# A change to a kernel

A Trainium2 kernel in Tile for eight cores. Each change is traced through the code before it is run; then its result is given, and at the end why.

## The inputs

From the reference program:

~~~python
kernel_name = 'mk_decoder_postln_d1_seqx_r4_14c534'
~~~

The reference program's inputs, by name, type and shape, before any split over the cores:

~~~text
x: bfloat16 [4, 512, 256]
ctx_1024: bfloat16 [4, 512, 256]
L0_attn_Wq: bfloat16 [256, 128]
L0_attn_Wk: bfloat16 [256, 128]
L0_attn_Wg1: bfloat16 [256, 16]
L0_attn_Wg2: bfloat16 [16, 128]
L0_attn_Wv: bfloat16 [256, 256]
L0_attn_Wg: bfloat16 [256, 256]
L0_attn_bg: bfloat16 [256]
L0_attn_Wo: bfloat16 [256, 256]
L0_xattn_W_q: bfloat16 [256, 256]
L0_xattn_W_k: bfloat16 [256, 256]
L0_xattn_W_v: bfloat16 [256, 256]
L0_xattn_W_o: bfloat16 [256, 256]
L0_xattn_b_o: bfloat16 [256]
L0_ffn_W_r: bfloat16 [256, 256]
L0_ffn_W_k: bfloat16 [256, 256]
L0_ffn_W_v: bfloat16 [256, 256]
L0_ffn_mu_r: bfloat16 [256]
L0_ffn_mu_k: bfloat16 [256]
~~~

## The kernel

This version passes the check below.

~~~python
import numpy as np
import concourse.bass as bass
import concourse.tile as tile
from concourse import mybir
from concourse.libnrt import PhysicalAddress, get_dma_mask_from_physical, logical_to_physical_core_id
BF = mybir.dt.bfloat16
F32 = mybir.dt.float32
ACTF = mybir.ActivationFunctionType
ALU = mybir.AluOpType
AX = mybir.AxisListType
GROUPS = [list(range(8))]
def input_shard_spec():
    b = (("core_a", "core_b"), None, None)
    return {"x": b, "ctx_1024": b}
def _consts():
    p = np.arange(128)
    ident = np.eye(128)
    ones = np.ones((128, 128))
    ones128 = np.full((128, 128), 1.0 / 128.0)
    later = (p[:, None] > p[None, :]).astype(np.float64)
    ind = (p[:, None] // 8 == np.arange(16)[None, :]).astype(np.float64)
    bd = (p[:, None] // 8 == np.arange(256)[None, :] // 16).astype(np.float64)
    return np.concatenate([ident, ones, ones128, later, ind, bd], axis=1)
def _np_bf16(a):
    import ml_dtypes
    return np.ascontiguousarray(a).astype(ml_dtypes.bfloat16)
def kernel(tc: tile.TileContext, ins: dict, outs: list) -> None:
    nc = tc.nc
    out = outs[0]
    cst_d = nc.inline_tensor(_np_bf16(_consts()), name="cst_tab")
    qm = (np.arange(128)[:, None] // 16 == np.arange(8)[None, :]).astype(np.float64)
    qmask_d = nc.inline_tensor(_np_bf16(np.repeat(qm[:, :, None], 128, axis=2)), name="qmask_tab")
    core = np.zeros((8, 128, 1))
    core[1::2] = 1.0
    core_d = nc.inline_tensor(core.astype(np.float32), name="core_tab")
    from contextlib import ExitStack
    V, A, G = nc.vector, nc.scalar, nc.gpsimd
    mm = nc.tensor.matmul
    with ExitStack() as es:
        sb = es.enter_context(tc.sbuf_pool(name="sb", bufs=1))
        ps2 = es.enter_context(tc.psum_pool(name="ps2", bufs=2))
        ps = es.enter_context(tc.psum_pool(name="ps", bufs=3))
        psa = es.enter_context(tc.psum_pool(name="psa", bufs=1))
        def S(shape, dt, name):
            return sb.tile(shape, dt, name=name)
        def P2(shape, name, dt=F32):
            return ps2.tile(shape, dt, name=name, tag="big")
        def P1(shape, name, dt=F32):
            return ps.tile(shape, dt, name=name, tag="one")
        def PA(shape, name, dt=F32):
            return psa.tile(shape, dt, name=name, tag="av")
        es.enter_context(tc.manual_schedule())
        todo = []
        def at(t, fn, *a):
            todo.append((t, len(todo), fn, a))
        epsc = S([128, 1], F32, "epsc")
        eps8 = S([128, 1], F32, "eps8")
        c40 = S([128, 1], F32, "c40")
        zero = S([128, 128], BF, "zero")
        wg1 = S([128, 2, 128], BF, "wg1")
        wg2 = S([128, 128], BF, "wg2")
        recv = S([128, 2], BF, "recv")
        every = [S([128, 8, 256], BF, f"every{T}") for T in range(2)]
        V.memset(wg1[:], 0.0)
        V.memset(wg2[:], 0.0)
        V.memset(epsc[:], 1e-5)
        V.memset(eps8[:], 8e-5)
        V.memset(c40[:], 40.0)
        V.memset(zero[:], 0.0)
        V.memset(recv[:], 0.0)
        x_d, c_d = ins["x"], ins["ctx_1024"]
        cst = S([128, 784], BF, "cst")
        xo = S([128, 2, 256], BF, "xo")
        xp = S([128, 2, 256], BF, "xp")
        ctx = S([128, 4, 256], BF, "ctx")
        flag = S([128, 1], F32, "flag")
        def wload(eng, name, cols, key):
            t = S([128, 2, cols], BF, name)
            eng.dma_start(out=t[:], in_=ins[key][:, :].rearrange("(n p) c -> p n c", p=128))
            return t
        def bload(eng, name, key):
            t = S([128, 256], BF, name)
            eng.dma_start(out=t[:], in_=ins[key][None, :].to_broadcast((128, 256)))
            return t
        wv = wload(nc.scalar, "wv", 256, "L0_attn_Wv")
        nc.scalar.dma_start(out=cst[:, 0:128], in_=cst_d[:, 0:128])
        nc.scalar.dma_start(out=wg1[:, :, 0:16], in_=ins["L0_attn_Wg1"][:, :].rearrange("(n p) c -> p n c", p=128))
        nc.scalar.dma_start(out=wg2[0:16, :], in_=ins["L0_attn_Wg2"][:, :])
        nc.scalar.preload_act_table_set("natural_log_exp_and_others")
        pid = nc.sync.partition_id()
        half = pid % 2
        nc.sync.dma_start(out=xo[:], in_=x_d[0, bass.ds(half * 256, 256), :].rearrange("(n p) c -> p n c", p=128))
        nc.sync.dma_start(out=xp[:], in_=x_d[0, 0:256, :].rearrange("(n p) c -> p n c", p=128))
        wk = wload(nc.sync, "wk", 128, "L0_attn_Wk")
        wq = wload(nc.sync, "wq", 128, "L0_attn_Wq")
        nc.sync.dma_start(out=flag[:], in_=core_d[bass.ds(pid, 1), :, :].rearrange("a p c -> p (a c)"))
        wg = wload(nc.sync, "wg", 256, "L0_attn_Wg")
        bg = bload(nc.sync, "bg", "L0_attn_bg")
        nc.sync.dma_start(out=ctx[:], in_=c_d[0].rearrange("(n p) c -> p n c", p=128))
        xwk = wload(nc.sync, "xwk", 256, "L0_xattn_W_k")
        xwv = wload(nc.sync, "xwv", 256, "L0_xattn_W_v")
        wo = wload(nc.sync, "wo", 256, "L0_attn_Wo")
        xwq = wload(nc.sync, "xwq", 256, "L0_xattn_W_q")
        bo = bload(nc.sync, "bo", "L0_xattn_b_o")
        xwo = wload(nc.sync, "xwo", 256, "L0_xattn_W_o")
        fwr = wload(nc.sync, "fwr", 256, "L0_ffn_W_r")
        fwk = wload(nc.sync, "fwk", 256, "L0_ffn_W_k")
        fwv = wload(nc.sync, "fwv", 256, "L0_ffn_W_v")
        mu = S([128, 2, 2], BF, "mu")
        qmask = S([128, 8, 128], BF, "qmask")
        nc.gpsimd.dma_start(out=cst[:, 128:784], in_=cst_d[:, 128:784])
        with nc.allow_non_contiguous_dma(reason="256 two-byte values each"):
            nc.gpsimd.dma_start(out=mu[:, 0, :], in_=ins["L0_ffn_mu_r"].rearrange("(n p) -> p n", p=128))
            nc.gpsimd.dma_start(out=mu[:, 1, :], in_=ins["L0_ffn_mu_k"].rearrange("(n p) -> p n", p=128))
        nc.gpsimd.dma_start(out=qmask[:], in_=qmask_d[:, :, :])
        ident = cst[:, 0:128]
        ones = cst[:, 128:256]
        ones128 = cst[:, 256:384]
        later = cst[:, 384:512]
        ind = cst[:, 512:528]
        bdm = cst[:, 528:784]
        va = S([128, 4, 16, 17], BF, "va")
        G.memset(va[:, :, :, 16:17], 1.0)
        def transpose(dst, src):
            nc.tensor.transpose(dst, src, ident)
        psum = {}
        def tsl(T):
            return slice(T * 128, (T + 1) * 128)
        def transposes(src, j, name):
            pt = psum[name] = P1([128, 2, 256], name, BF)
            for i in range(2):
                for c in range(2):
                    transpose(pt[:, c, i * 128 : (i + 1) * 128], src[:, j + i, c * 128 : (c + 1) * 128])
        wvc = S([128, 2, 256], BF, "wvc")
        wvm = S([128, 32], F32, "wvm")
        wvr = S([128, 2, 16, 16, 8], BF, "wvr")
        def head_means():
            V.tensor_reduce(wvm[:], wv[:].rearrange("p c (h v) -> p (c h) v", v=16), AX.X, ALU.add)
            V.tensor_scalar(wvm[:], wvm[:], 1.0 / 16.0, None, ALU.mult)
        def centre(c):
            V.tensor_tensor(
                wvc[:, c, :].rearrange("p (h v) -> p h v", v=16),
                wv[:, c, :].rearrange("p (h v) -> p h v", v=16),
                wvm[:, 16 * c : 16 * c + 16].unsqueeze(2).to_broadcast((128, 16, 16)),
                ALU.subtract,
            )
        def replicate(eng, c, b):
            eng.tensor_copy(
                out=wvr[:, c, 8 * b : 8 * b + 8],
                in_=wvc[:, c, :].rearrange("p (h v) -> p v h", v=16)[:, 8 * b : 8 * b + 8, :].unsqueeze(3).to_broadcast((128, 8, 16, 8)),
            )
        wg1T = S([128, 256], BF, "wg1T")
        wgg = S([128, 2, 128], BF, "wgg")
        def g1t():
            p = psum["g1"] = P1([128, 256], "g1p", BF)
            for c in range(2):
                transpose(p[:, c * 128 : (c + 1) * 128], wg1[:, c, :])
        def g12():
            p = psum["g12"] = P1([128, 2, 128], "ggp")
            for c in range(2):
                mm(p[:, c, :], lhsT=wg1T[:, c * 128 : (c + 1) * 128], rhs=wg2[:], start=True, stop=True)
        xoT = S([128, 2, 256], BF, "xoT")
        xpT = S([128, 2, 256], BF, "xpT")
        qkT = S([128, 2, 256], BF, "qkT")
        ga = S([128, 2, 128], F32, "ga")
        lown = S([128, 2, 128], F32, "lown")
        g = S([128, 2, 128], F32, "g")
        gz = S([128, 8, 128], F32, "gz")
        def lanes(name, w_, T):
            p = psum[name, T] = P1([128, 128], name)
            for c in range(2):
                mm(p[:], lhsT=w_[:, c, :], rhs=xoT[:, c, tsl(T)], start=c == 0, stop=c == 1)
        def lcopy(name, i, T):
            A.copy(out=qkT[:, i, tsl(T)], in_=psum[name, T][:])
        def gates_a(T):
            A.activation(ga[:, T, :], psum["kg", T][:], ACTF.Abs)
            A.activation(ga[:, T, :], ga[:, T, :], ACTF.Exp, scale=-1.0)
        def gates_b(T):
            A.activation(ga[:, T, :], ga[:, T, :], ACTF.Ln, bias=1.0)
        def gates_c(T):
            V.scalar_tensor_tensor(lown[:, T, :], psum["kg", T][:], 0.0, ga[:, T, :], ALU.min, ALU.subtract)
        def gates_d(T):
            A.activation(g[:, T, :], lown[:, T, :], ACTF.Exp, scale=1.0 / 16.0)
        def gates_rep():
            G.memset(gz[:, :, 0:1], 0.0)
            G.tensor_copy(out=gz[:, :, 1:128], in_=g[:, 1, 1:128].unsqueeze(1).to_broadcast((128, 8, 127)))
        vrs = S([128, 2, 2, 8, 128], BF, "vrs")
        u = S([128, 2, 2, 8, 128], BF, "u")
        st = S([128, 2, 2, 8, 128], BF, "st")
        w = S([128, 2, 2, 8, 128], BF, "w")
        def values(name, T, b, j0=0, n=8):
            vr = psum[name] = P2([128, n, 128], name)
            for j in range(n):
                for c in range(2):
                    mm(vr[:, j, :], lhsT=wvr[:, c, 8 * b + j0 + j].rearrange("p h k -> p (h k)"), rhs=xoT[:, c, tsl(T)], start=c == 0, stop=c == 1)
        def vcopy(name, T, b):
            A.copy(out=vrs[:, T, b], in_=psum[name][:])
        def umul(eng, T, b, j0=0, n=8, name=None):
            src = psum[name][:] if name else vrs[:, T, b, j0 : j0 + n]
            eng.tensor_tensor(u[:, T, b, j0 : j0 + n], src, qkT[:, 0, tsl(T)].unsqueeze(1).to_broadcast((128, n, 128)), ALU.mult)
        def wmul(eng, T, b, j0=0, n=8):
            eng.tensor_tensor(w[:, T, b, j0 : j0 + n], st[:, T, b, j0 : j0 + n], qkT[:, 1, tsl(T)].unsqueeze(1).to_broadcast((128, n, 128)), ALU.mult)
        def scan(T, b, j, n=1):
            V.tensor_tensor_scan(
                st[:, T, b, j : j + n, :].rearrange("p j f -> p (j f)"),
                g[:, T, :] if n == 1 else gz[:, 0:n, :].rearrange("p j f -> p (j f)"),
                u[:, T, b, j : j + n, :].rearrange("p j f -> p (j f)"),
                0.0,
                ALU.mult,
                ALU.add,
            )
        def scans(T, b, j0, j1):
            for j in range(j0, j1):
                scan(T, b, j)
        at(2.6, head_means)
        at(3.5, centre, 0)
        at(3.5, g1t)
        at(3.9, lambda: V.tensor_copy(out=wg1T[:], in_=psum["g1"][:]))
        at(4.0, replicate, G, 0, 0)
        at(4.1, centre, 1)
        at(4.3, g12)
        at(4.45, replicate, V, 1, 0)
        at(4.5, transposes, xo, 0, "xoTp")
        at(5.0, lambda: V.tensor_copy(out=wgg[:], in_=psum["g12"][:]))
        at(5.0, replicate, G, 0, 1)
        at(5.1, transposes, xp, 0, "xpTp")
        at(5.15, lambda: A.copy(out=xoT[:, :, 128:256], in_=psum["xoTp"][:, :, 128:256]))
        at(5.4, lambda: V.tensor_copy(out=xoT[:, :, 0:128], in_=psum["xoTp"][:, :, 0:128]))
        at(5.45, lambda: V.tensor_copy(out=xpT[:], in_=psum["xpTp"][:]))
        at(5.6, lanes, "kg", wgg, 1)
        at(5.7, lanes, "k", wk, 1)
        at(5.8, replicate, V, 1, 1)
        at(5.85, values, "vr10a", 1, 0, 0, 4)
        at(5.9, gates_a, 1)
        at(6.4, lcopy, "k", 0, 1)
        at(6.5, gates_b, 1)
        at(6.9, gates_c, 1)
        at(7.0, umul, V, 1, 0, 0, 4, "vr10a")
        at(7.1, gates_d, 1)
        at(7.3, values, "vr10b", 1, 0, 4, 4)
        at(7.5, gates_rep)
        at(7.8, scans, 1, 0, 0, 4)
        at(8.9, umul, V, 1, 0, 4, 4, "vr10b")
        at(9.7, scans, 1, 0, 4, 8)
        at(8.2, values, "vr11", 1, 1)
        at(9.1, vcopy, "vr11", 1, 1)
        at(10.0, lanes, "q", wq, 1)
        at(10.6, lcopy, "q", 1, 1)
        at(10.4, umul, G, 1, 1, 4, 4)
        at(11.1, umul, V, 1, 1, 0, 4)
        at(11.6, wmul, G, 1, 0)
        at(12.0, scan, 1, 1, 0, 4)
        at(14.0, scan, 1, 1, 4, 4)
        at(15.5, wmul, V, 1, 1)
        tm = [(1, 0), (1, 1), (0, 0)]
        gt = S([128, 3, 128], F32, "gt")
        ltok = S([128, 3, 128], BF, "ltok")
        vt = S([128, 3, 256], BF, "vt")
        er = S([128, 3, 128], F32, "er")
        kt = S([128, 3, 128], BF, "kt")
        dec = S([128, 2, 128], F32, "dec")
        qd = S([128, 3, 128], BF, "qd")
        bds = S([128, 2, 256], BF, "bds")
        def tokens(name, w_, pool):
            p = psum[name] = pool([128, 3, 128], name)
            for i, (a, n) in enumerate(tm):
                for c in range(2):
                    mm(p[:, i, :], lhsT=(xoT, xpT)[a][:, c, tsl(n)], rhs=w_[:, c, :], start=c == 0, stop=c == 1)
        def tvalues(i):
            a, n = tm[i]
            p = psum["vp%d" % i] = P1([128, 256], "vp")
            for c in range(2):
                mm(p[:], lhsT=(xoT, xpT)[a][:, c, tsl(n)], rhs=wvc[:, c, :], start=c == 0, stop=c == 1)
        def tvcopy(i):
            p = psum["vp%d" % i]
            if tm[i][0]:
                A.activation(vt[:, i, :], p[:], ACTF.Copy, scale=flag[:])
            else:
                A.copy(out=vt[:, i, :], in_=p[:])
        def tgates_a():
            A.activation(gt[:], psum["kt"][:], ACTF.Abs)
            A.activation(gt[:], gt[:], ACTF.Exp, scale=-1.0)
            A.activation(gt[:], gt[:], ACTF.Ln, bias=1.0)
        def tgates_b():
            V.scalar_tensor_tensor(ltok[:], psum["kt"][:], 0.0, gt[:], ALU.min, ALU.subtract)
        def suffix():
            rp = psum["rp"] = P1([128, 3, 128], "rp")
            mm(rp[:, 0, :], lhsT=later, rhs=ltok[:, 0, :], start=True, stop=False)
            mm(rp[:, 0, :], lhsT=ones, rhs=ltok[:, 1, :], start=False, stop=True)
            mm(rp[:, 1, :], lhsT=later, rhs=ltok[:, 1, :], start=True, stop=True)
            mm(rp[:, 2, :], lhsT=later, rhs=ltok[:, 2, :], start=True, stop=True)
        def states():
            stp = psum["st"] = P1([128, 2, 256], "stp")
            mm(stp[:, 0, :], lhsT=kt[:, 0, :], rhs=vt[:, 0, :], start=True, stop=False)
            mm(stp[:, 0, :], lhsT=kt[:, 1, :], rhs=vt[:, 1, :], start=False, stop=True)
            mm(stp[:, 1, :], lhsT=kt[:, 2, :], rhs=vt[:, 2, :], start=True, stop=True)
        def decay(T):
            V.tensor_tensor_scan(dec[:, T, :], g[:, T, :], zero[:], 1.0, ALU.mult, ALU.add)
        def qdecay():
            G.tensor_tensor(qd[:, 0:2, :], dec[:], qkT[:, 1, :].rearrange("p (t f) -> p t f", t=2), ALU.mult)
            G.tensor_scalar(qd[:, 2, :], qd[:, 1, :], dec[:, 0, 127:128], None, ALU.mult)
        at(6.9, tokens, "kt", wgg, P1)
        at(7.6, tgates_a)
        at(8.85, tgates_b)
        at(9.2, suffix)
        at(9.6, tokens, "kp", wk, PA)
        at(10.2, lambda: A.activation(er[:], psum["rp"][:], ACTF.Exp, scale=1.0 / 16.0))
        for i in range(3):
            at(10.3 + i * 0.3, tvalues, i)
            at(10.8 + i * 0.4, tvcopy, i)
        at(11.3, lambda: V.tensor_tensor(kt[:], psum["kp"][:], er[:], ALU.mult))
        at(12.2, states)
        at(13.2, lambda: V.tensor_tensor(bds[:], psum["st"][:], bdm.unsqueeze(1).to_broadcast((128, 2, 256)), ALU.mult))
        at(11.3, lanes, "kg", wgg, 0)
        at(11.4, lanes, "k", wk, 0)
        at(11.5, lanes, "q", wq, 0)
        at(11.9, gates_a, 0)
        at(12.3, gates_b, 0)
        at(12.35, lcopy, "k", 0, 0)
        at(12.36, lcopy, "q", 1, 0)
        at(12.7, gates_c, 0)
        at(12.8, gates_d, 0)
        at(13.2, decay, 1)
        at(13.4, decay, 0)
        at(13.7, qdecay)
        at(12.3, values, "vr00", 0, 0)
        at(14.3, vcopy, "vr00", 0, 0)
        at(13.5, values, "vr01", 0, 1)
        at(15.2, vcopy, "vr01", 0, 1)
        at(15.2, umul, G, 0, 0, 0, 4)
        at(16.3, umul, G, 0, 0, 4, 4)
        at(17.4, umul, G, 0, 1)
        ez = S([128, 2, 256], F32, "ez")
        zc = S([128, 2, 256], F32, "zc")
        gate = S([128, 2, 256], F32, "gate")
        def gate_mm(T):
            zp = psum["z"] = P1([128, 256], "zp")
            for c in range(2):
                mm(zp[:], lhsT=xoT[:, c, tsl(T)], rhs=wg[:, c, :], start=c == 0, stop=False)
            mm(zp[:], lhsT=ones128, rhs=bg[:], start=False, stop=True)
        def gate_a(T):
            A.activation(zc[:, T, :], psum["z"][:], ACTF.Relu, bias=c40[:])
            A.activation(ez[:, T, :], zc[:, T, :], ACTF.Exp, scale=-1.0, bias=c40[:])
        def gate_b(T):
            A.activation(ez[:, T, :], ez[:, T, :], ACTF.Ln, bias=1.0)
            A.activation(ez[:, T, :], ez[:, T, :], ACTF.Exp, scale=-1.0)
        def gate_out(T):
            V.scalar_tensor_tensor(gate[:, T, :], zc[:, T, :], 40.0, ez[:, T, :], ALU.subtract, ALU.mult)
        at(12.2, gate_mm, 1)
        at(12.9, gate_a, 1)
        at(13.7, gate_b, 1)
        at(15.45, gate_out, 1)
        at(18.9, gate_mm, 0)
        at(21.0, gate_a, 0)
        at(23.0, gate_b, 0)
        at(24.5, gate_out, 0)
        x2 = S([128, 2, 256], BF, "x2")
        x2T = S([128, 2, 260], BF, "x2T")
        x1s = S([128, 2, 256], BF, "x1s")
        qbds = S([128, 2, 2, 8, 128], BF, "qbds")
        mvs, rss = {}, {}
        def ln_stats(yp, name):
            st6 = S([128, 6], F32, name + "6")
            mvs[name] = S([128, 2], F32, name + "mv")
            V.bn_stats(out=st6[:], in_=yp)
            V.bn_aggr(out=mvs[name][:], in_=st6[:])
        def ln_rs(name):
            rs = rss[name] = S([128, 1], F32, name + "rs")
            A.activation(rs[:], mvs[name][:, 1:2], ACTF.Ln, bias=epsc[:])
            A.activation(rs[:], rs[:], ACTF.Exp, scale=-0.5)
        def ln_out(yp, name, dst):
            V.tensor_scalar(dst, yp, mvs[name][:, 0:1], rss[name][:], ALU.subtract, ALU.mult)
        def transpose_tile(src, name):
            pt = psum[name] = P1([128, 2, 128], name, BF)
            for c in range(2):
                transpose(pt[:, c, :], src[:, c * 128 : (c + 1) * 128])
        sqs = S([128, 2, 256], F32, "sqs")
        ss = S([128, 2, 16], F32, "ss")
        ogs = S([128, 2, 256], F32, "ogs")
        ogn = S([128, 2, 256], BF, "ogn")
        ogT = S([128, 2, 2, 128], BF, "ogT")
        x1T = S([128, 2, 2, 128], BF, "x1T")
        qs = S([128, 2, 2, 128], BF, "qs")
        def o_mm(T):
            op = psum["o%d" % T] = P1([128, 256], "op")
            opv = op[:].rearrange("p (h v) -> p h v", v=16)
            mm(op[:], lhsT=qd[:, T, :], rhs=bds[:, T, :], start=True, stop=False, skip_group_check=True)
            if T == 1:
                mm(op[:], lhsT=qd[:, 2, :], rhs=bds[:, 0, :], start=False, stop=False, skip_group_check=True)
            for b in range(2):
                for j in range(8):
                    mm(opv[:, :, 8 * b + j], lhsT=w[:, T, b, j, :], rhs=ind, start=False, stop=True, skip_group_check=True)
        def o_sq(T):
            op = psum["o%d" % T]
            A.activation(sqs[:, T, :], op[:], ACTF.Square)
        def o_sum(T):
            V.tensor_reduce(ss[:, T, :], sqs[:, T, :].rearrange("p (h v) -> p h v", v=16), AX.X, ALU.add)
            V.tensor_tensor(ogs[:, T, :], psum["o%d" % T][:], gate[:, T, :], ALU.mult)
        def o_rs(T):
            A.activation(ss[:, T, :], ss[:, T, :], ACTF.Ln, scale=1.0 / 16.0, bias=eps8[:])
            A.activation(ss[:, T, :], ss[:, T, :], ACTF.Exp, scale=-0.5)
        def o_norm(T):
            V.tensor_tensor(
                ogn[:, T, :].rearrange("p (h v) -> p h v", v=16),
                ogs[:, T, :].rearrange("p (h v) -> p h v", v=16),
                ss[:, T, :].unsqueeze(2).to_broadcast((128, 16, 16)),
                ALU.mult,
            )
        def y1_mm(T):
            yp = psum["y1%d" % T] = P1([128, 256], "y1")
            mm(yp[:], lhsT=ident, rhs=xo[:, T, :], start=True, stop=False)
            for c in range(2):
                mm(yp[:], lhsT=ogT[:, T, c, :], rhs=wo[:, c, :], start=False, stop=c == 1)
        def q_mm(T):
            qp = psum["q%d" % T] = P1([128, 2, 128], "qp")
            for d in range(2):
                for c in range(2):
                    mm(qp[:, d, :], lhsT=xwq[:, c, d * 128 : (d + 1) * 128], rhs=x1T[:, T, c, :], start=c == 0, stop=c == 1)
        def q_bd(T, d):
            V.tensor_tensor(qbds[:, T, d], qmask[:], qs[:, T, d, :].unsqueeze(1).to_broadcast((128, 8, 128)), ALU.mult)
        def evac(copy, dst, name):
            copy(out=dst, in_=psum[name][:])
        def tail(T, copy, times):
            n = "t%d" % T
            steps = [
                (o_mm, T),
                (o_sq, T),
                (o_sum, T),
                (o_rs, T),
                (o_norm, T),
                (transpose_tile, ogn[:, T, :], n + "og"),
                (evac, copy, ogT[:, T], n + "og"),
                (y1_mm, T),
                (lambda: ln_stats(psum["y1%d" % T][:], n + "l1"),),
                (ln_rs, n + "l1"),
                (lambda: ln_out(psum["y1%d" % T][:], n + "l1", x1s[:, T, :]),),
                (transpose_tile, x1s[:, T, :], n + "x1"),
                (evac, copy, x1T[:, T], n + "x1"),
                (q_mm, T),
                (evac, copy, qs[:, T], "q%d" % T),
                (q_bd, T, 0),
                (q_bd, T, 1),
            ]
            assert len(steps) == len(times)
            for t, (fn, *a) in zip(times, steps):
                at(t, fn, *a)
        tail(1, A.copy, [16.1, 16.7, 17.1, 17.6, 18.0, 18.5, 18.8, 19.1, 19.8, 20.4, 20.9, 21.5, 21.9, 22.2, 22.8, 23.1, 23.7])
        at(16.0, scans, 0, 0, 0, 3)
        at(18.3, scans, 0, 0, 3, 7)
        at(20.2, scan, 0, 0, 7)
        at(20.25, scan, 0, 1, 0)
        at(20.25, wmul, G, 0, 0)
        at(21.3, scans, 0, 1, 1, 6)
        at(24.3, scans, 0, 1, 6, 8)
        at(24.4, wmul, V, 0, 1)
        ctxT = S([128, 2, 512], BF, "ctxT")
        kcT = S([128, 2, 512], BF, "kcT")
        def kc_mm(d):
            p = psum["kc"] = P1([128, 512], "kcp")
            for c in range(2):
                mm(p[:], lhsT=xwk[:, c, d * 128 : (d + 1) * 128], rhs=ctxT[:, c, :], start=c == 0, stop=c == 1)
        def vc_mm(k):
            p = psum["vc%d" % k] = P1([128, 256], "vcp")
            for c in range(2):
                mm(p[:], lhsT=ctxT[:, c, k * 128 : (k + 1) * 128], rhs=xwv[:, c, :], start=c == 0, stop=c == 1)
        def vc_copy(k):
            A.copy(out=va[:, k, :, 0:16], in_=psum["vc%d" % k][:].rearrange("p (h v) -> p h v", v=16))
        for i, j in enumerate((0, 2)):
            at(14.6 + i * 0.1, transposes, ctx, j, "ctxTp%d" % i)
            at(15.9 + i * 0.1, lambda j=j, i=i: A.copy(out=ctxT[:, :, j * 128 : (j + 2) * 128], in_=psum["ctxTp%d" % i][:]))
        for d in range(2):
            at((16.5, 17.5)[d], kc_mm, d)
            at((17.2, 18.2)[d], lambda d=d: A.copy(out=kcT[:, d, :], in_=psum["kc"][:]))
        for k in range(4):
            at((17.9, 18.55, 19.4, 20.3)[k], vc_mm, k)
            at((18.3, 19.2, 19.9, 20.5)[k], vc_copy, k)
        muf = S([128, 2, 2], F32, "muf")
        omu = S([128, 2, 2], F32, "omu")
        wmix = S([128, 2, 2, 2, 256], BF, "wmix")
        wvT = S([128, 2, 256], BF, "wvT")
        fT = S([128, 2, 2, 256], BF, "fT")
        def mu_prep():
            G.tensor_copy(out=muf[:], in_=mu[:])
            G.tensor_scalar(omu[:], muf[:], -1.0, 1.0, ALU.mult, ALU.add)
        def f_tr(i, wf):
            pt = psum["f%d" % i] = P1([128, 2, 256], "fwt", BF)
            for d in range(2):
                for c in range(2):
                    transpose(pt[:, c, d * 128 : (d + 1) * 128], wf[:, d, c * 128 : (c + 1) * 128])
        def f_scale(i):
            for c in range(2):
                G.tensor_scalar(wmix[:, i, 0, c, :], fT[:, i, c, :], muf[:, i, c : c + 1], None, ALU.mult)
                G.tensor_scalar(wmix[:, i, 1, c, :], fT[:, i, c, :], omu[:, i, c : c + 1], None, ALU.mult)
        at(24.0, mu_prep)
        for i, wf in ((0, fwr), (1, fwk), (2, fwv)):
            t = (28.0, 29.5, 31.0)[i]
            at(t, f_tr, i, wf)
            at(t + 0.3, evac, V.tensor_copy, fT[:, i] if i < 2 else wvT[:], "f%d" % i)
            if i < 2:
                at(t + 0.7, f_scale, i)
        units = [(T, d, k) for T in (1, 0) for d in range(2) for k in range(4)]
        pts = {}
        def scores(n):
            T, d, k = units[n]
            scp = psum["s%d" % n] = P2([128, 8, 128], "scp")
            for hh in range(2):
                mm(scp[:, 4 * hh : 4 * hh + 4, :], lhsT=kcT[:, d, k * 128 : (k + 1) * 128], rhs=qbds[:, T, d, 4 * hh : 4 * hh + 4, :], start=True, stop=True)
        def expo(n):
            pts[n] = sb.tile([128, 8, 128], BF, name="pt", tag="pt", bufs=4)
            A.activation(pts[n][:], psum["s%d" % n][:], ACTF.Exp, scale=0.25)
        def av(n):
            T, d, k = units[n]
            if d + k == 0:
                psum["av%d" % T] = PA([128, 16, 17], "av")
            for h in range(8):
                mm(psum["av%d" % T][:, 8 * d + h, :], lhsT=pts[n][:, h, :], rhs=va[:, k, 8 * d + h, :], start=d + k + h == 0, stop=k == 3, skip_group_check=True)
        E1, E0 = 25.0, 34.5
        for n in range(16):
            t = E1 + 0.95 * n if n < 8 else E0 + 0.95 * (n - 8)
            at(t, expo, n)
            at(t - 0.9, scores, n)
            at(t + 0.95, av, n)
        tail(0, V.tensor_copy, [25.7, 26.3, 26.6, 27.2, 27.6, 28.1, 28.4, 28.7, 29.3, 29.8, 30.3, 30.9, 31.2, 31.4, 32.0, 32.4, 33.0])
        mbd = S([128, 2, 8, 16], BF, "mbd")
        pq = S([128, 2, 512], BF, "pq")
        nmax = S([128, 1], BF, "nmax")
        safe_f = S([1, 1], F32, "safe_f")
        safe = S([1, 1], mybir.dt.int32, "safe")
        reg = {}
        def m_mm():
            p = psum["m"] = P1([128, 2, 8, 16], "mq")
            for d in range(2):
                for c in range(2):
                    blk = xwq[:, c, d * 128 : (d + 1) * 128]
                    mm(p[:, d].rearrange("p h v -> p (h v)"), lhsT=blk, rhs=blk, start=c == 0, stop=c == 1)
        def m_mask():
            V.tensor_tensor(mbd[:], psum["m"][:], qmask[:, :, 0:16].unsqueeze(1).to_broadcast((128, 2, 8, 16)), ALU.mult)
        def kn_mm(d):
            p = psum["kn"] = P1([128, 512], "kn")
            mm(p[:], lhsT=mbd[:, d].rearrange("p h v -> p (h v)"), rhs=kcT[:, d, :], start=True, stop=True)
        def kn_mul(d):
            V.tensor_tensor(pq[:, d, :], psum["kn"][:], kcT[:, d, :], ALU.mult)
        def kn_sum():
            p = psum["n2"] = P1([128, 4, 2, 8], "n2")
            for k in range(4):
                for d in range(2):
                    mm(p[:, k, d, :], lhsT=pq[:, d, k * 128 : (k + 1) * 128], rhs=qmask[:, :, 0], start=True, stop=True)
        def kn_max():
            V.tensor_reduce(nmax[:], psum["n2"][:].rearrange("p k d h -> p (k d h)"), AX.X, ALU.max)
        def kn_t():
            p = psum["nt"] = P1([1, 128], "nt")
            mm(p[:], lhsT=nmax[:], rhs=ident, start=True, stop=True)
        def kn_cmp():
            V.tensor_reduce(safe_f[:], psum["nt"][:], AX.X, ALU.max)
            V.tensor_scalar(safe[:], safe_f[:], 324.0, None, ALU.is_le)
        ENG = (mybir.EngineType.PE, mybir.EngineType.Activation, mybir.EngineType.DVE)
        def kn_load():
            reg["safe"] = nc.values_load(safe[0:1, 0:1], engines=ENG, min_val=0, max_val=1, skip_runtime_bounds_check_because="a comparison's result")
        at(26.4, m_mm)
        at(27.25, m_mask)
        at(27.4, kn_mm, 0)
        at(28.2, kn_mul, 0)
        at(28.9, kn_mm, 1)
        at(29.8, kn_mul, 1)
        at(30.5, kn_sum)
        at(30.7, kn_max)
        at(31.3, kn_t)
        at(31.6, kn_cmp)
        at(32.5, kn_load)
        negm = S([128, 128], BF, "negm")
        negmT = S([128, 128], BF, "negmT")
        mrow = S([128, 16], F32, "mrow")
        mbk = S([128, 2, 8, 128], BF, "mbk")
        def exact(T):
            pool = P1 if T else P2
            for d in range(2):
                for h in range(8):
                    p = pool([128, 512], "qk")
                    mm(p[:], lhsT=qbds[:, T, d, h, :], rhs=kcT[:, d, :], start=True, stop=True)
                    V.tensor_reduce(mrow[:, 8 * d + h : 8 * d + h + 1], p[:], AX.X, ALU.max)
            V.memset(negm[:], 0.0)
            V.tensor_scalar(negm[:, 0:16], mrow[:], -1.0, None, ALU.mult)
            p = pool([128, 128], "nm", BF)
            transpose(p[:], negm[:])
            V.tensor_copy(out=negmT[:], in_=p[:])
            for d in range(2):
                V.tensor_tensor(
                    mbk[:, d],
                    negmT[:].unsqueeze(1).to_broadcast((128, 8, 128)),
                    ident[:, 8 * d : 8 * d + 8].unsqueeze(2).to_broadcast((128, 8, 128)),
                    ALU.mult,
                )
            for d in range(2):
                for k in range(4):
                    for hh in range(2):
                        p = pool([128, 4, 128], "sx")
                        mm(p[:], lhsT=kcT[:, d, k * 128 : (k + 1) * 128], rhs=qbds[:, T, d, 4 * hh : 4 * hh + 4, :], start=True, stop=False)
                        mm(p[:], lhsT=ones, rhs=mbk[:, d, 4 * hh : 4 * hh + 4, :], start=False, stop=True)
                        pt = sb.tile([128, 4, 128], BF, name="px", tag="px", bufs=2)
                        A.activation(pt[:], p[:], ACTF.Exp, scale=0.25)
                        for h in range(4):
                            hd = 8 * d + 4 * hh + h
                            mm(psum["av%d" % T][:, hd, :], lhsT=pt[:, h, :], rhs=va[:, k, hd, :], start=d + k + hh + h == 0, stop=k == 3, skip_group_check=True)
        def guard(T):
            with tc.If(reg["safe"] == 0, preferred_fallthrough_block=False):
                exact(T)
        at(E0 - 0.3, guard, 1)
        at(E0 + 0.95 * 8 + 0.25, guard, 0)
        at_ = S([128, 2, 256], BF, "at")
        atT = S([128, 2, 2, 128], BF, "atT")
        rc = S([128, 2, 16], F32, "rc")
        def a_norm(T):
            avp = psum["av%d" % T]
            V.reciprocal(rc[:, T, :], avp[:, :, 16])
            V.tensor_tensor(at_[:, T, :].rearrange("p (h v) -> p h v", v=16), avp[:, :, 0:16], rc[:, T, :].unsqueeze(2).to_broadcast((128, 16, 16)), ALU.mult)
        def y2_a(T):
            y2 = psum["y2%d" % T] = P1([128, 256], "y2")
            mm(y2[:], lhsT=ident, rhs=x1s[:, T, :], start=True, stop=False)
            mm(y2[:], lhsT=ones128, rhs=bo[:], start=False, stop=False)
        def y2_b(T):
            for c in range(2):
                mm(psum["y2%d" % T][:], lhsT=atT[:, T, c, :], rhs=xwo[:, c, :], start=False, stop=c == 1)
        def finish(T, times):
            n = "t%d" % T
            steps = [
                (a_norm, T),
                (transpose_tile, at_[:, T, :], n + "at"),
                (evac, V.tensor_copy, atT[:, T], n + "at"),
                (y2_a, T),
                (y2_b, T),
                (lambda: ln_stats(psum["y2%d" % T][:], n + "l2"),),
                (ln_rs, n + "l2"),
                (lambda: ln_out(psum["y2%d" % T][:], n + "l2", x2[:, T, :]),),
                (transpose_tile, x2[:, T, :], n + "x2"),
                (evac, V.tensor_copy, x2T[:, :, 1 + T * 128 : 129 + T * 128], n + "x2"),
            ]
            assert len(steps) == len(times)
            for t, (fn, *a) in zip(times, steps):
                at(t, fn, *a)
        finish(1, [34.3, 35.0, 35.3, 35.4, 36.0, 36.5, 37.2, 37.7, 38.2, 38.5])
        E = E0 + 0.95 * 8
        finish(0, [E + 0.5, E + 1.2, E + 1.5, E - 0.4, E + 1.7, E + 2.3, E + 3.0, E + 3.4, E + 4.0, E + 4.3])
        x3 = [S([128, 256], BF, f"x3{T}") for T in range(2)]
        er_ = S([128, 2, 256], F32, "er_")
        kr = S([128, 2, 2, 128], BF, "kr")
        ka = S([128, 2, 2, 128], BF, "ka")
        y3 = S([128, 2, 256], F32, "y3")
        def cols(T, i, lo=0, hi=128):
            return slice(1 - i + T * 128 + lo, 1 - i + T * 128 + hi)
        def f_tiles(T):
            if T:
                p = P1([128, 512], "frk")
                psum["r1"], psum["k1"] = p[:, 0:256], p[:, 256:512].rearrange("p (d f) -> p d f", d=2)
            else:
                psum["r0"], psum["k0"] = P2([128, 256], "fr")[:], P2([128, 2, 128], "fk")[:]
        def r_mm(T, i, start):
            p = psum["r%d" % T]
            for c in range(2):
                mm(p, lhsT=x2T[:, c, cols(T, i)], rhs=wmix[:, 0, i, c, :], start=start and c == 0, stop=i == 1, skip_group_check=True)
        def k_mm(T, i, lo, hi, start=False):
            p = psum["k%d" % T]
            for d in range(2):
                for c in range(2):
                    mm(p[:, d, lo:hi], lhsT=wmix[:, 1, i, c, d * 128 : (d + 1) * 128], rhs=x2T[:, c, cols(T, i, lo, hi)], start=start and d + c == 0, stop=i == 1, skip_group_check=True)
        def f_relu(T):
            A.activation(kr[:, T], psum["k%d" % T], ACTF.Relu)
        def f_square(T):
            V.tensor_tensor(ka[:, T], kr[:, T], kr[:, T], ALU.mult)
        def sig_a(T):
            A.activation(er_[:, T, :], psum["r%d" % T], ACTF.Exp, scale=-1.0)
        def sig_b(T):
            V.tensor_scalar(er_[:, T, :], er_[:, T, :], 1e18, 1.0, ALU.min, ALU.add)
        def sig_c(T):
            A.activation(er_[:, T, :], er_[:, T, :], ACTF.Ln)
            A.activation(er_[:, T, :], er_[:, T, :], ACTF.Exp, scale=-1.0)
        def o3_mm(T):
            fp = psum["fo%d" % T] = (PA if T else P1)([128, 256], "fo")
            for d in range(2):
                mm(fp[:], lhsT=ka[:, T, d, :], rhs=wvT[:, d, :], start=d == 0, stop=d == 1)
        def y3_a(T):
            V.tensor_tensor(y3[:, T, :], psum["fo%d" % T][:], er_[:, T, :], ALU.mult)
            V.tensor_tensor(y3[:, T, :], y3[:, T, :], x2[:, T, :], ALU.add)
            ln_stats(y3[:, T, :], "t%dl3" % T)
        def y3_b(T):
            ln_out(y3[:, T, :], "t%dl3" % T, x3[T][:])
        at(39.0, f_tiles, 1)
        at(39.0, r_mm, 1, 0, True)
        at(39.5, k_mm, 1, 0, 0, 128)
        at(40.0, k_mm, 1, 1, 1, 128)
        F = E + 4.6
        at(F - 0.5, lambda: V.tensor_copy(out=x2T[:, :, 0], in_=recv[:]))
        at(F, r_mm, 1, 1, False)
        at(F + 0.1, k_mm, 1, 1, 0, 1)
        at(F + 0.2, f_tiles, 0)
        at(F + 0.3, r_mm, 0, 0, True)
        at(F + 0.4, r_mm, 0, 1, False)
        at(F + 0.5, k_mm, 0, 0, 0, 128, True)
        at(F + 0.6, k_mm, 0, 1, 0, 128)
        at(F + 0.4, f_relu, 1)
        at(F + 0.5, f_square, 1)
        at(F + 0.7, sig_a, 1)
        at(F + 0.8, sig_b, 1)
        at(F + 0.9, sig_a, 0)
        at(F + 0.95, sig_b, 0)
        at(F + 1.0, sig_c, 1)
        at(F + 1.3, o3_mm, 1)
        at(F + 2.0, f_relu, 0)
        at(F + 2.2, f_square, 0)
        at(F + 2.3, sig_c, 0)
        at(F + 2.4, y3_a, 1)
        at(F + 2.5, o3_mm, 0)
        at(F + 3.0, ln_rs, "t1l3")
        at(F + 3.1, y3_b, 1)
        at(F + 3.2, y3_a, 0)
        at(F + 4.2, ln_rs, "t0l3")
        at(F + 4.5, y3_b, 0)
        lastc = S([128, 2], BF, "lastc")
        def phys(arm, r):
            return logical_to_physical_core_id(arm.logical - arm.logical % 8 + r, arm.node_id_4)
        def send(arm, to, dst, src, sem):
            me = phys(arm, arm.logical % 8)
            pa = PhysicalAddress.from_phys(phys(arm, to), node_id=arm.node_id_4)
            cc.remote_dma(dst, src, remote_sem=sem, pid=pa.pnc, routing_id=pa.rid, dma_engine_mask=get_dma_mask_from_physical(me, phys(arm, to)))
        def incs(arm, senders, to):
            return sum(get_dma_mask_from_physical(phys(arm, r), phys(arm, to)).bit_count() for r in senders)
        ov = out[:, :, :].rearrange("b (h t p) c -> t p (b h) c", h=2, p=128)
        def exchange_last():
            G.tensor_copy(out=lastc[:], in_=x2T[:, :, 256])
            for arm in tc.SwitchCoreId([mybir.EngineType.Pool]):
                r = arm.logical % 8
                if r % 2 == 0:
                    send(arm, r + 1, recv[:], lastc[:], cc.sems[0])
                else:
                    cc.wait_inc(cc.sems[0], incs(arm, [r - 1], r), acquire=[recv[:]])
        def gather(T):
            for arm in tc.SwitchCoreId([mybir.EngineType.Pool, mybir.EngineType.SP]):
                r = arm.logical % 8
                if r:
                    send(arm, 0, every[T][:, r, :], x3[T][:], cc.sems[1 + T])
                else:
                    nc.sync.dma_start(out=ov[T, :, 0, :], in_=x3[T][:])
                    cc.wait_inc(cc.sems[1 + T], incs(arm, range(1, 8), 0), acquire=[every[T][:]])
                    nc.sync.dma_start(out=ov[T, :, 1:8, :], in_=every[T][:, 1:8, :])
        at(38.7, exchange_last)
        at(F + 4.6, gather, 1)
        at(F + 6.1, gather, 0)
        cc = es.enter_context(tc.collective(replica_groups=GROUPS, shared_outs=[recv[:], every[0][:], every[1][:]], sems=3))
        for t, i, fn, a in sorted(todo, key=lambda e: e[:2]):
            fn(*a)
~~~

## The check

Each version is built for the chip and then run in the instruction-level simulator with its race detector on. The run must end, and the outputs must be finite and agree with the reference within bounds. A version can fail by a data race, a semaphore race, a deadlock, NaN or inf, wrong values, a read of memory that it has not written, or a refusal by the build. The simulator fills memory that was never written with NaN and refuses most reads of bytes that still belong to an earlier tile. Tile gives a tile its slot at its first write; tiles of one tag take their slots in the order in which the code first writes them, while other ready work may be reordered; a deadlock over slots is found when the kernel is built.

## Change 1, to the kernel above

~~~diff
--- before.py
+++ after.py
@@ -53,9 +53,9 @@
         todo = []
         def at(t, fn, *a):
             todo.append((t, len(todo), fn, a))
-        epsc = S([128, 1], F32, "epsc")
-        eps8 = S([128, 1], F32, "eps8")
         c40 = S([128, 1], F32, "c40")
+        mhalf = S([128, 16], F32, "mhalf")
+        G.memset(mhalf[:], -0.5)
         zero = S([128, 128], BF, "zero")
         wg1 = S([128, 2, 128], BF, "wg1")
         wg2 = S([128, 128], BF, "wg2")
@@ -63,8 +63,6 @@
         every = [S([128, 8, 256], BF, f"every{T}") for T in range(2)]
         V.memset(wg1[:], 0.0)
         V.memset(wg2[:], 0.0)
-        V.memset(epsc[:], 1e-5)
-        V.memset(eps8[:], 8e-5)
         V.memset(c40[:], 40.0)
         V.memset(zero[:], 0.0)
         V.memset(recv[:], 0.0)
@@ -247,11 +245,11 @@
         at(10.0, lanes, "q", wq, 1)
         at(10.6, lcopy, "q", 1, 1)
         at(10.4, umul, G, 1, 1, 4, 4)
-        at(11.1, umul, V, 1, 1, 0, 4)
-        at(11.6, wmul, G, 1, 0)
-        at(12.0, scan, 1, 1, 0, 4)
-        at(14.0, scan, 1, 1, 4, 4)
-        at(15.5, wmul, V, 1, 1)
+        at(11.5, umul, G, 1, 1, 0, 4)
+        at(12.8, wmul, G, 1, 0)
+        at(14.9, scan, 1, 1, 0, 4)
+        at(12.4, scan, 1, 1, 4, 4)
+        at(16.0, wmul, V, 1, 1)
         tm = [(1, 0), (1, 1), (0, 0)]
         gt = S([128, 3, 128], F32, "gt")
         ltok = S([128, 3, 128], BF, "ltok")
@@ -297,8 +295,8 @@
         def decay(T):
             V.tensor_tensor_scan(dec[:, T, :], g[:, T, :], zero[:], 1.0, ALU.mult, ALU.add)
         def qdecay():
-            G.tensor_tensor(qd[:, 0:2, :], dec[:], qkT[:, 1, :].rearrange("p (t f) -> p t f", t=2), ALU.mult)
-            G.tensor_scalar(qd[:, 2, :], qd[:, 1, :], dec[:, 0, 127:128], None, ALU.mult)
+            for T in (1, 0):
+                G.tensor_tensor(qd[:, T, :], dec[:, T, :], qkT[:, 1, tsl(T)], ALU.mult)
         at(6.9, tokens, "kt", wgg, P1)
         at(7.6, tgates_a)
         at(8.85, tgates_b)
@@ -308,9 +306,9 @@
         for i in range(3):
             at(10.3 + i * 0.3, tvalues, i)
             at(10.8 + i * 0.4, tvcopy, i)
-        at(11.3, lambda: V.tensor_tensor(kt[:], psum["kp"][:], er[:], ALU.mult))
+        at(12.0, lambda: V.tensor_tensor(kt[:], psum["kp"][:], er[:], ALU.mult))
         at(12.2, states)
-        at(13.2, lambda: V.tensor_tensor(bds[:], psum["st"][:], bdm.unsqueeze(1).to_broadcast((128, 2, 256)), ALU.mult))
+        at(13.5, lambda: V.tensor_tensor(bds[:], psum["st"][:], bdm.unsqueeze(1).to_broadcast((128, 2, 256)), ALU.mult))
         at(11.3, lanes, "kg", wgg, 0)
         at(11.4, lanes, "k", wk, 0)
         at(11.5, lanes, "q", wq, 0)
@@ -320,16 +318,18 @@
         at(12.36, lcopy, "q", 1, 0)
         at(12.7, gates_c, 0)
         at(12.8, gates_d, 0)
-        at(13.2, decay, 1)
-        at(13.4, decay, 0)
-        at(13.7, qdecay)
+        at(14.0, decay, 1)
+        at(14.1, decay, 0)
+        at(14.2, qdecay)
+        at(15.85, lambda: A.activation(qd[:, 2, :], qd[:, 1, :], ACTF.Copy, scale=dec[:, 0, 127:128]))
         at(12.3, values, "vr00", 0, 0)
-        at(14.3, vcopy, "vr00", 0, 0)
+        at(15.0, vcopy, "vr00", 0, 0)
         at(13.5, values, "vr01", 0, 1)
-        at(15.2, vcopy, "vr01", 0, 1)
-        at(15.2, umul, G, 0, 0, 0, 4)
-        at(16.3, umul, G, 0, 0, 4, 4)
-        at(17.4, umul, G, 0, 1)
+        at(17.3, vcopy, "vr01", 0, 1)
+        at(16.0, umul, G, 0, 0, 0, 4)
+        at(17.95, umul, G, 0, 0, 4, 4)
+        at(19.0, umul, G, 0, 1, 0, 4)
+        at(20.35, umul, G, 0, 1, 4, 4)
         ez = S([128, 2, 256], F32, "ez")
         zc = S([128, 2, 256], F32, "zc")
         gate = S([128, 2, 256], F32, "gate")
@@ -348,12 +348,12 @@
             V.scalar_tensor_tensor(gate[:, T, :], zc[:, T, :], 40.0, ez[:, T, :], ALU.subtract, ALU.mult)
         at(12.2, gate_mm, 1)
         at(12.9, gate_a, 1)
-        at(13.7, gate_b, 1)
-        at(15.45, gate_out, 1)
-        at(18.9, gate_mm, 0)
-        at(21.0, gate_a, 0)
-        at(23.0, gate_b, 0)
-        at(24.5, gate_out, 0)
+        at(16.15, gate_b, 1)
+        at(16.8, gate_out, 1)
+        at(21.6, gate_mm, 0)
+        at(22.9, gate_a, 0)
+        at(24.0, gate_b, 0)
+        at(25.8, gate_out, 0)
         x2 = S([128, 2, 256], BF, "x2")
         x2T = S([128, 2, 260], BF, "x2T")
         x1s = S([128, 2, 256], BF, "x1s")
@@ -364,10 +364,10 @@
             mvs[name] = S([128, 2], F32, name + "mv")
             V.bn_stats(out=st6[:], in_=yp)
             V.bn_aggr(out=mvs[name][:], in_=st6[:])
+            V.tensor_scalar(mvs[name][:, 1:2], mvs[name][:, 1:2], 1e-5, None, ALU.add)
         def ln_rs(name):
             rs = rss[name] = S([128, 1], F32, name + "rs")
-            A.activation(rs[:], mvs[name][:, 1:2], ACTF.Ln, bias=epsc[:])
-            A.activation(rs[:], rs[:], ACTF.Exp, scale=-0.5)
+            G.tensor_tensor(rs[:], mvs[name][:, 1:2], mhalf[:, 0:1], ALU.pow)
         def ln_out(yp, name, dst):
             V.tensor_scalar(dst, yp, mvs[name][:, 0:1], rss[name][:], ALU.subtract, ALU.mult)
         def transpose_tile(src, name):
@@ -395,10 +395,10 @@
             A.activation(sqs[:, T, :], op[:], ACTF.Square)
         def o_sum(T):
             V.tensor_reduce(ss[:, T, :], sqs[:, T, :].rearrange("p (h v) -> p h v", v=16), AX.X, ALU.add)
-            V.tensor_tensor(ogs[:, T, :], psum["o%d" % T][:], gate[:, T, :], ALU.mult)
+            V.tensor_scalar(ss[:, T, :], ss[:, T, :], 16 * 8e-5, None, ALU.add)
+            V.scalar_tensor_tensor(ogs[:, T, :], psum["o%d" % T][:], 4.0, gate[:, T, :], ALU.mult, ALU.mult)
         def o_rs(T):
-            A.activation(ss[:, T, :], ss[:, T, :], ACTF.Ln, scale=1.0 / 16.0, bias=eps8[:])
-            A.activation(ss[:, T, :], ss[:, T, :], ACTF.Exp, scale=-0.5)
+            G.tensor_tensor(ss[:, T, :], ss[:, T, :], mhalf[:], ALU.pow)
         def o_norm(T):
             V.tensor_tensor(
                 ogn[:, T, :].rearrange("p (h v) -> p h v", v=16),
@@ -444,15 +444,15 @@
             assert len(steps) == len(times)
             for t, (fn, *a) in zip(times, steps):
                 at(t, fn, *a)
-        tail(1, A.copy, [16.1, 16.7, 17.1, 17.6, 18.0, 18.5, 18.8, 19.1, 19.8, 20.4, 20.9, 21.5, 21.9, 22.2, 22.8, 23.1, 23.7])
-        at(16.0, scans, 0, 0, 0, 3)
-        at(18.3, scans, 0, 0, 3, 7)
-        at(20.2, scan, 0, 0, 7)
-        at(20.25, scan, 0, 1, 0)
-        at(20.25, wmul, G, 0, 0)
-        at(21.3, scans, 0, 1, 1, 6)
-        at(24.3, scans, 0, 1, 6, 8)
-        at(24.4, wmul, V, 0, 1)
+        tail(1, A.copy, [16.7, 17.0, 17.3, 17.65, 18.0, 18.4, 18.7, 19.0, 19.6, 20.1, 20.4, 21.0, 21.3, 21.6, 22.0, 22.3, 22.9])
+        at(17.7, scan, 0, 0, 0)
+        at(18.4, scans, 0, 0, 1, 5)
+        at(20.1, scan, 0, 0, 5)
+        at(20.9, scans, 0, 0, 6, 8)
+        at(21.5, scans, 0, 1, 0, 2)
+        at(21.5, wmul, G, 0, 0)
+        at(23.5, scans, 0, 1, 2, 8)
+        at(25.6, wmul, V, 0, 1)
         ctxT = S([128, 2, 512], BF, "ctxT")
         kcT = S([128, 2, 512], BF, "kcT")
         def kc_mm(d):
@@ -467,13 +467,13 @@
             A.copy(out=va[:, k, :, 0:16], in_=psum["vc%d" % k][:].rearrange("p (h v) -> p h v", v=16))
         for i, j in enumerate((0, 2)):
             at(14.6 + i * 0.1, transposes, ctx, j, "ctxTp%d" % i)
-            at(15.9 + i * 0.1, lambda j=j, i=i: A.copy(out=ctxT[:, :, j * 128 : (j + 2) * 128], in_=psum["ctxTp%d" % i][:]))
+            at((18.2, 18.95)[i], lambda j=j, i=i: A.copy(out=ctxT[:, :, j * 128 : (j + 2) * 128], in_=psum["ctxTp%d" % i][:]))
         for d in range(2):
-            at((16.5, 17.5)[d], kc_mm, d)
-            at((17.2, 18.2)[d], lambda d=d: A.copy(out=kcT[:, d, :], in_=psum["kc"][:]))
+            at((19.45, 20.15)[d], kc_mm, d)
+            at((20.1, 20.6)[d], lambda d=d: A.copy(out=kcT[:, d, :], in_=psum["kc"][:]))
         for k in range(4):
-            at((17.9, 18.55, 19.4, 20.3)[k], vc_mm, k)
-            at((18.3, 19.2, 19.9, 20.5)[k], vc_copy, k)
+            at((20.8, 21.7, 22.1, 22.5)[k], vc_mm, k)
+            at((21.5, 22.3, 22.55, 22.8)[k], vc_copy, k)
         muf = S([128, 2, 2], F32, "muf")
         omu = S([128, 2, 2], F32, "omu")
         wmix = S([128, 2, 2, 2, 256], BF, "wmix")
@@ -489,11 +489,11 @@
                     transpose(pt[:, c, d * 128 : (d + 1) * 128], wf[:, d, c * 128 : (c + 1) * 128])
         def f_scale(i):
             for c in range(2):
-                G.tensor_scalar(wmix[:, i, 0, c, :], fT[:, i, c, :], muf[:, i, c : c + 1], None, ALU.mult)
-                G.tensor_scalar(wmix[:, i, 1, c, :], fT[:, i, c, :], omu[:, i, c : c + 1], None, ALU.mult)
+                V.tensor_scalar(wmix[:, i, 0, c, :], fT[:, i, c, :], muf[:, i, c : c + 1], None, ALU.mult)
+                V.tensor_scalar(wmix[:, i, 1, c, :], fT[:, i, c, :], omu[:, i, c : c + 1], None, ALU.mult)
         at(24.0, mu_prep)
         for i, wf in ((0, fwr), (1, fwk), (2, fwv)):
-            t = (28.0, 29.5, 31.0)[i]
+            t = (35.6, 36.4, 40.0)[i]
             at(t, f_tr, i, wf)
             at(t + 0.3, evac, V.tensor_copy, fT[:, i] if i < 2 else wvT[:], "f%d" % i)
             if i < 2:
@@ -514,13 +514,13 @@
                 psum["av%d" % T] = PA([128, 16, 17], "av")
             for h in range(8):
                 mm(psum["av%d" % T][:, 8 * d + h, :], lhsT=pts[n][:, h, :], rhs=va[:, k, 8 * d + h, :], start=d + k + h == 0, stop=k == 3, skip_group_check=True)
-        E1, E0 = 25.0, 34.5
+        E1, E0 = 23.9, 33.0
         for n in range(16):
             t = E1 + 0.95 * n if n < 8 else E0 + 0.95 * (n - 8)
             at(t, expo, n)
             at(t - 0.9, scores, n)
             at(t + 0.95, av, n)
-        tail(0, V.tensor_copy, [25.7, 26.3, 26.6, 27.2, 27.6, 28.1, 28.4, 28.7, 29.3, 29.8, 30.3, 30.9, 31.2, 31.4, 32.0, 32.4, 33.0])
+        tail(0, V.tensor_copy, [26.4, 26.6, 26.9, 27.6, 27.9, 28.3, 28.5, 28.7, 29.1, 29.6, 29.9, 30.4, 30.6, 30.9, 31.2, 31.5, 32.1])
         mbd = S([128, 2, 8, 16], BF, "mbd")
         pq = S([128, 2, 512], BF, "pq")
         nmax = S([128, 1], BF, "nmax")
@@ -556,17 +556,17 @@
         ENG = (mybir.EngineType.PE, mybir.EngineType.Activation, mybir.EngineType.DVE)
         def kn_load():
             reg["safe"] = nc.values_load(safe[0:1, 0:1], engines=ENG, min_val=0, max_val=1, skip_runtime_bounds_check_because="a comparison's result")
-        at(26.4, m_mm)
-        at(27.25, m_mask)
-        at(27.4, kn_mm, 0)
-        at(28.2, kn_mul, 0)
-        at(28.9, kn_mm, 1)
-        at(29.8, kn_mul, 1)
-        at(30.5, kn_sum)
-        at(30.7, kn_max)
-        at(31.3, kn_t)
-        at(31.6, kn_cmp)
-        at(32.5, kn_load)
+        at(27.4, m_mm)
+        at(28.05, m_mask)
+        at(32.0, kn_mm, 0)
+        at(32.7, kn_mul, 0)
+        at(32.9, kn_mm, 1)
+        at(33.4, kn_mul, 1)
+        at(34.0, kn_sum)
+        at(34.3, kn_max)
+        at(34.6, kn_t)
+        at(34.8, kn_cmp)
+        at(35.2, kn_load)
         negm = S([128, 128], BF, "negm")
         negmT = S([128, 128], BF, "negmT")
         mrow = S([128, 16], F32, "mrow")
@@ -604,7 +604,7 @@
         def guard(T):
             with tc.If(reg["safe"] == 0, preferred_fallthrough_block=False):
                 exact(T)
-        at(E0 - 0.3, guard, 1)
+        at(36.2, guard, 1)
         at(E0 + 0.95 * 8 + 0.25, guard, 0)
         at_ = S([128, 2, 256], BF, "at")
         atT = S([128, 2, 2, 128], BF, "atT")
@@ -637,7 +637,7 @@
             assert len(steps) == len(times)
             for t, (fn, *a) in zip(times, steps):
                 at(t, fn, *a)
-        finish(1, [34.3, 35.0, 35.3, 35.4, 36.0, 36.5, 37.2, 37.7, 38.2, 38.5])
+        finish(1, [36.3, 37.0, 37.3, 37.4, 37.7, 38.2, 38.7, 39.0, 39.6, 39.8])
         E = E0 + 0.95 * 8
         finish(0, [E + 0.5, E + 1.2, E + 1.5, E - 0.4, E + 1.7, E + 2.3, E + 3.0, E + 3.4, E + 4.0, E + 4.3])
         x3 = [S([128, 256], BF, f"x3{T}") for T in range(2)]
@@ -683,10 +683,10 @@
             ln_stats(y3[:, T, :], "t%dl3" % T)
         def y3_b(T):
             ln_out(y3[:, T, :], "t%dl3" % T, x3[T][:])
-        at(39.0, f_tiles, 1)
-        at(39.0, r_mm, 1, 0, True)
-        at(39.5, k_mm, 1, 0, 0, 128)
-        at(40.0, k_mm, 1, 1, 1, 128)
+        at(40.3, f_tiles, 1)
+        at(40.3, r_mm, 1, 0, True)
+        at(40.4, k_mm, 1, 0, 0, 128)
+        at(40.5, k_mm, 1, 1, 1, 128)
         F = E + 4.6
         at(F - 0.5, lambda: V.tensor_copy(out=x2T[:, :, 0], in_=recv[:]))
         at(F, r_mm, 1, 1, False)
@@ -741,7 +741,7 @@
                     nc.sync.dma_start(out=ov[T, :, 0, :], in_=x3[T][:])
                     cc.wait_inc(cc.sems[1 + T], incs(arm, range(1, 8), 0), acquire=[every[T][:]])
                     nc.sync.dma_start(out=ov[T, :, 1:8, :], in_=every[T][:, 1:8, :])
-        at(38.7, exchange_last)
+        at(40.1, exchange_last)
         at(F + 4.6, gather, 1)
         at(F + 6.1, gather, 0)
         cc = es.enter_context(tc.collective(replica_groups=GROUPS, shared_outs=[recv[:], every[0][:], every[1][:]], sems=3))
~~~

### Trace

1. Hunks in order.
- `epsc`, `eps8` go; `mhalf` [128,16] F32 arrives, set by `G.memset`.
- Lane T=1, block 1: the `umul` of columns 0:4 moves to G, and the scans and `wmul`s move.
- `qdecay` is split per T; the `qd[:, 2, :]` product moves to ACT at 15.85.
- `kt`, `bds`, `decay`, `vcopy`, `umul` and gate times move.
- `ln_stats` adds 1e-5 to the variance; `ln_rs` and `o_rs` become `G.tensor_tensor(..., ALU.pow)`; `o_sum` adds 16·8e-5 and scales by 4.
- `tail(1)`, T=0 scans, `ctxT`/`kcT`/`va` times (tag "one", 3 slots) move.
- `f_scale` goes to V; weight transposes go to 35.6, 36.4 and 40.0.
- `E1, E0` become 23.9 and 33.0, moving `scores`, `expo`, `av` (tags "big", "pt", "av").
- `tail(0)`, the `kn_*` chain, `guard(1)` (now 36.2), `finish(1)` (now from 36.3), `f_tiles` and `exchange_last` move.

2. Removed names. Does anything still read `epsc` or `eps8`? Their printed uses were `bias=epsc[:]` in `ln_rs` and `bias=eps8[:]` in `o_rs`, both replaced. `mhalf` is written whole by `G.memset(mhalf[:], -0.5)` before all timed work, and its shape [128,16] matches `ss[:, T, :]`, with `mhalf[:, 0:1]` matching [128,1].

3. Arithmetic. Before: (ss/16 + 8e-5)^-0.5. Now: (ss + 16·8e-5)^-0.5 is a quarter of that, and `ogs` carries the factor 4.0. These agree. For the norms, var + 1e-5 raised to -0.5 is the same function, and all G operands are F32 in SBUF, so GpSimd's ban on PSUM is respected. The Trainium skill does not say whether GpSimd's `tensor_tensor` takes `pow`; that stays a small uncertainty.

4. Lane T=1, block 1. G `umul` on 4:8 at 10.4 and 0:4 at 11.5 read `vrs` (copied at 9.1). `scan(1,1,4,4)` at 12.4 and `scan(1,1,0,4)` at 14.9 follow the matching products. `wmul` V at 16.0 follows both scans, and `o_mm(1)` at 16.7 follows that. The new `wmul(G,1,0)` at 12.8 reads `qkT` written at 10.6. Every read has a prior writer.

5. `qd`. The `qdecay` at 14.2 writes slices 1 and 0 after both `decay` calls (14.0, 14.1). ACT at 15.85 reads `qd[:, 1, :]` and `dec[:, 0, 127:128]`, then `o_mm(1)` reads slice 2 at 16.7. Same values as before, with the writer ahead of the reader.

6. Tag "one", three slots. The tight stretch: z0 (21.6 to 22.9), q1 (21.6 to 22.0), vc1 (21.7 to 22.3), vc2 (22.1 to 22.55), vc3 (22.5 to 22.8). Would vc2 have to wait for z0's `gate_a` at 22.9, behind `vc_copy(2)` at 22.55 on the same ACT queue? Only under strict rotation. Slots come from a free pool, so vc2 takes q1's slot, emptied at 22.0, and vc3 takes vc1's, emptied at 22.3. The earlier version had the same pattern (z0 live 18.9 to 21.0 while vc3 was filled at 20.3 and copied at 20.5), which strict rotation would also have blocked. At 18.4, ctxTp0 has been copied (18.2); at 19.0, ctxTp1 has (18.95). No cycle here.

7. Tag "av", pool `psa`, `bufs=1`. The users in order are "kp" at 9.6 (read at 12.0), "av" for T=1, "av" for T=0, then "fo" for T=1. `units` lists T=1 for n=0..7 and T=0 for n=8..15.
- n=0: `expo` 23.9, `av` 24.85, first write of av1.
- n=7: `expo` 23.9+6.65=30.55, `av` 31.5.
- n=8: d+k=0, so `psum["av%d" % T] = PA([128, 16, 17], "av")` makes a second tile. `av(8)` sits at 33.0+0.95 = 33.95.
- n=9 and n=10: `av` at 34.9 and 35.85.
- n=15: `av` at 33.0+6.65+0.95 = 40.6.

8. When is av1 done with? Its accessors after 31.5 are `guard(1)`, whose `exact(1)` writes `psum["av%d" % T][:, hd, :]` with matmuls, now at 36.2, and `a_norm(1)`, which reads `avp[:, :, 16]` and `avp[:, :, 0:16]` on V, now at 36.3. So the single slot is released only after 36.3, while the next tile of that tag is first written at 33.95.

9. Before the change the order was `guard(1)` 34.2, `a_norm(1)` 34.3, `av(8)` 34.5+0.95 = 35.45. The release came ahead of the new write. The change moves the guard by +2.0 and `av(8)` by -1.5, which inverts the pair.

10. Is this merely a stall, which V could resolve by running `a_norm(1)` while PE waits? PE order from there: `av(8)` 33.95, `kn_sum` 34.0, `kn_t` 34.6, f0 transposes 35.6, the value load of `safe`, then the `If` at 36.2. `a_norm(1)` follows the `If` in program order and depends on the matmuls to av1 inside it. PE is one of `ENG`, and `exact(1)` needs PE inside the block. Under `tc.manual_schedule()` PE takes its instructions in the written order, so it cannot enter the `If` past `av(8)`.

11. Second edge of the same loop: `safe` comes from `kn_cmp` (34.8), which needs `kn_t` and `kn_sum`, both behind `av(8)` on PE. V therefore blocks at `kn_max` (34.3), before `a_norm(1)`. PE waits for V's `a_norm(1)`, and V waits for PE's `kn_sum`.

12. Could reordering save it? `kn_sum` and `kn_t` cannot be hoisted over `av(8)`, because `tc.manual_schedule()` keeps each engine's instructions in the written order. The `If` remains too: its body is scheduled as one unit, and `av(8)` to `av(10)` precede it in the code, so they would have to cross the block to come after `a_norm(1)`, which the written order on PE forbids. Tile's slot order within the tag stays as written. No release can occur before the block.

13. Remaining places. `f_scale` on V reads `fT` and `muf`, all SBUF and written earlier. `f_tiles(1)` at 40.3 follows f2's copy at 40.3 by insertion order, with y20 (40.2) the other live tile. `exchange_last` at 40.1 follows the `x2T` write at 39.8. `gate_out(0)` at 25.8 precedes `o_sum(0)` at 26.9. Nothing earlier in the code fails outright.

14. Weighing. The arithmetic and early moves hold. The one-slot "av" tag is certain on every schedule: the T=0 tile needs the slot that only `a_norm(1)`, beyond `guard(1)`, gives back. The forecast is a deadlock over that slot, most likely found at the build. The `pow` legality is a much weaker doubt.

Verdict before the run: it deadlocks (chance of passing: 4 in 100).

### Result

The version deadlocked.

~~~text
concourse.bass_interp.DeadlockException: Deadlock detected!
Tile av_746 (needed by I-747, InstMatmult from kernel.py::516) is waiting for a slot of tag 'av' (without tag= or offset=, a tile's tag is its name) of pool 'psa' (bufs=1); all of that tag's slots are held by av_575.
If the tiles on a line above must be live at the same time, raise bufs= for their tag or give some of them another tag.
Core 0, ins I-748, InstMatmult from kernel.py::516 deadlocked waiting for instruction I-747, InstMatmult from kernel.py::516 to start in instruction I-748
Core 0, ins I-749, InstMatmult from kernel.py::516 deadlocked waiting for instruction I-748, InstMatmult from kernel.py::516 to start in instruction I-749
Core 0, ins I-751, InstMatmult from kernel.py::516 deadlocked waiting for instruction I-749, InstMatmult from kernels/tile_own_c
~~~

## Trying a fix

Steps 7 to 10 found this fault: `av_746` is the T=0 tile, first written by `av(8)` at 33.95, and `av_575` is the T=1 tile, held until `a_norm(1)` at 36.3. A repair must place `av(8)` after 36.3; here it also goes before `expo(12)` at 36.8, because `pt` has four slots.

~~~diff
--- before.py
+++ after.py
@@ -520,5 +520,5 @@
             at(t, expo, n)
             at(t - 0.9, scores, n)
-            at(t + 0.95, av, n)
+            at(t + 0.95 if n < 8 else max(t + 0.95, 36.5), av, n)
         tail(0, V.tensor_copy, [26.4, 26.6, 26.9, 27.6, 27.9, 28.3, 28.5, 28.7, 29.1, 29.6, 29.9, 30.4, 30.6, 30.9, 31.2, 31.5, 32.1])
         mbd = S([128, 2, 8, 16], BF, "mbd")
~~~

`av(8)`, `av(9)` and `av(10)` now stand at 36.5 in that order, behind `a_norm(1)`, so the T=1 tile is released first. Tiles 8 to 11 fill the four `pt` slots, and `expo(12)` at 36.8 finds `av(8)` ahead of it. `exact(1)` draws on tag "one", whose tiles are all read before 36.2. The remaining risks are a later slot conflict, the legality of `pow` on GpSimd and a value fault that the deadlock hid. None shows in the code. Chance of passing: 87 in 100.

The patched version passed the check.

The run confirms the order: with `av(8)` behind `a_norm(1)`, the kernel builds and passes; it was not run on a chip. The patch cures the fault and gives up placing `av(8)`, `av(9)` and `av(10)` ahead of `guard(1)`. "A repair must place `av(8)` after 36.3" is too strong: moving the `kn_*` chain, `guard(1)` and `a_norm(1)` ahead of 33.95 is another order to try.

## Why change 1 failed

The rule is that a one-slot tag gives its slot to the next tile only after every accessor of the current one. The check's text supplies the slot at first write, and the code supplies the accessors, those inside the `If` included. Before the change, `guard(1)` at 34.2 and `a_norm(1)` at 34.3 stood ahead of `av(8)` at 34.5 + 0.95 = 35.45.

On a chip. The build stops while the instructions are being ordered, so no program exists and nothing reaches a chip.

The trace in hindsight. The forecast was right, by the true cause. Steps 7 to 10 decided it, and their times for `av(8)`, `guard(1)` and `a_norm(1)` recount correctly.

Step 10 has one false order: "f0 transposes 35.6, the value load of `safe`, then the `If`". `kn_load` is at 35.2, before the 35.6 transposes; the conclusion is unaffected.

Step 12 rests on the written order that `tc.manual_schedule()` keeps on each engine, and the result bears it out. Step 3's doubt about `pow` on GpSimd is settled for the checker: the patched version keeps those lines and passes.

To carry over. When a retiming moves the first write of the next tile of a one-slot tag, compare it with the last access of the tile holding the slot, including accesses inside and behind an `If` on the same engine.
